# A change to a kernel

A Trainium2 kernel in raw Bass. Each change is traced through the code before it is run; then its result is given, and at the end why.

## The inputs

From the reference program:

~~~python
kernel_name = 'mk_adaln_ffn_d2_seqx_r8_380e8b'
~~~

The reference program's inputs, by name, type and shape:

~~~text
x: float32 [128, 32, 512]
cond_128: float32 [128, 128]
fside_S_0: float32 [32]
L0_cond_W0: float32 [128, 128]
L0_cond_b0: float32 [128]
L0_cond_W1: float32 [128, 128]
L0_cond_b1: float32 [128]
L0_cond_W2: float32 [128, 8]
L0_cond_b2: float32 [8]
L0_cond_weight: float32 [8, 32, 32, 1]
L0_cond_bias_k: float32 [8, 32]
L0_ffn_W_base: float32 [512, 512]
L0_ffn_b_base: float32 [512]
L0_ffn_lora_A: float32 [16, 8, 512]
L0_ffn_lora_B: float32 [16, 512, 8]
L0_ffn_router_W: float32 [16, 512]
L0_ffn_router_b: float32 [16]
L0_ffn_domain_prior: float32 [16]
L0_ffn_active: int32 [4]
L1_cond_weight: float32 [32, 8, 9]
L1_cond_c_weight: float32 [32, 128]
L1_ffn_base_W: float32 [512, 512]
L1_ffn_gate_W: float32 [28, 512]
L1_ffn_lora_A: float32 [28, 8, 512]
L1_ffn_lora_B: float32 [28, 512, 8]
~~~

## The kernel

This version passes the check below. Parts that the changes do not touch are left out, as marked.

~~~python
import numpy as np
import concourse.bass as bass
from concourse import mybir
from contextlib import ExitStack
P = 128
BATCH, CH, D = 128, 32, 512
BT = P // CH
NT = BATCH // BT
HC = D // P
NPH, NQ = 4, D // 4
GROUPS, GC, TAPS = 4, 8, 9
CG = BT * GROUPS
WIN = 12
KIM = WIN * GC
NQP = NQ + 2
E0, ACT0, R = 16, 4, 8
L0N = ACT0 * R
Z0N = L0N + ACT0
E1 = 28
L1N = E1 * R
H1N = L1N + E1
HB = L1N // 2
K1 = HB + 1
K0 = 3 * L0N + 5
MK = 8
SCALING = 2.0
EPS = 1e-12
UNROLL, LAG = 4, 2
C_COND, C_W0, C_W1, C_W2, C_B2, C_B0, C_B1, C_FS, C_CW = 0, 128, 256, 384, 392, 400, 401, 402, 403
C_END = C_CW + CH
class Tile:
    def __init__(self, i, c):
        self.i, self.c = i, c
    def __add__(self, n):
        return Tile(self.i, self.c + n)
    def n(self):
        return self.c if self.i is None else self.i * UNROLL + self.c
    def mod(self, m):
        return self.c % m
    def over(self, m):
        return self.c // m if self.i is None else self.i * (UNROLL // m) + self.c // m
    def live(self):
        return self.i is not None or 0 <= self.c < NT
def steps(engine, step, first, last, loop_from, loops):
    for c in range(first, loop_from):
        step(Tile(None, c))
    with engine.Fori(0, loops) as i:
        for u in range(UNROLL):
            step(Tile(i, loop_from + u))
    for c in range(loop_from + loops * UNROLL, last + 1):
        step(Tile(None, c))
def build(nc, x, pack, kw, experts, router, active, b_base, w0, w1, a1, b1, wc, out):
    f32, f32r, i32, u32 = mybir.dt.float32, mybir.dt.float32r, mybir.dt.int32, mybir.dt.uint32
    ALU = mybir.AluOpType
    ACT = mybir.ActivationFunctionType
    X = mybir.AxisListType.X
    ctx = ExitStack()
    with ctx:
        def sb(name, shape, dt=f32):
            return ctx.enter_context(nc.sbuf_tensor(name, shape, dt))
        def pb(name):
            return ctx.enter_context(nc.psum_tensor(name, [P, 512], f32))
        def sem(name):
            return ctx.enter_context(nc.semaphore(name))
        scratch = nc.dram_tensor("x1_scratch", (NT, P, NPH, NQP), f32, kind="Internal").ap()
# ... lines 66 to 76 left out
        w0_hi = sb("w0_hi", [P, HC, Z0N + D], f32r)
        w0_lo = sb("w0_lo", [P, HC, Z0N + D], f32r)
        w1_hi = sb("w1_hi", [P, HC, D], f32r)
        w1_lo = sb("w1_lo", [P, HC, D], f32r)
        a1_hi = sb("a1_hi", [P, HC, H1N], f32r)
        a1_lo = sb("a1_lo", [P, HC, H1N], f32r)
        b0_round = sb("b0_round", [K0, D], f32r)
        b0_stack = sb("b0_stack", [K0, D], f32r)
        b1_hi = sb("b1_hi", [K1, 2, D], f32r)
        b1_lo = sb("b1_lo", [K1, 2, D], f32r)
        mix = sb("mix", [P, NT, P])
        ident = sb("ident", [P, P])
# ... lines 89 to 103 left out
        a0_sum = sb("a0_sum", [P, Z0N])
# ... lines 105 to 115 left out
        beta0 = sb("beta0", [P, NT])
        beta1 = sb("beta1", [P, NT])
        beta5 = sb("beta5", [P, NT, 5])
# ... lines 119 to 136 left out
        g0t = sb("g0t", [K0, P], f32r)
        x1 = sb("x1", [P, 4, NPH, NQP])
        win = sb("win", [KIM, 2, CG, NQ])
        cv = sb("cv", [P, D])
        c1_hi = sb("c1_hi", [P, NPH, P], f32r)
        c1_lo = sb("c1_lo", [P, NPH, P], f32r)
# ... lines 143 to 154 left out
        g1 = sb("g1", [P, 2, K1])
        g1t_hi = sb("g1t_hi", [K1, 2, P], f32r)
        g1t_lo = sb("g1t_lo", [K1, 2, P], f32r)
        y_sb = sb("y_sb", [P, 2, D])
        p_y0ab = ctx.enter_context(nc.psum_tensor("p_y0ab", [P, 2 * 512], f32))
        p_y0a, p_y0b = p_y0ab[:, 0:512], p_y0ab[:, 512:1024]
        p_c0, p_g = pb("p_c0"), pb("p_g")
        p_cv, p_c1, p_h1, p_y1 = pb("p_cv"), pb("p_c1"), pb("p_h1"), pb("p_y1")
        p_g1t = p_g[0:K1, 0:2 * P].rearrange("p (a n) -> p a n", a=2)
        p_g0t = p_g[0:K0, 2 * P:3 * P]
        NY = D // 2
# ... lines 166 to 172 left out
        y_stored = [sem(f"y_stored{n}") for n in range(2)]
        zeroed_id, ident_done, ones_done, picks_zeroed = sem("zeroed_id"), sem("ident_done"), sem("ones_done"), sem("picks_zeroed")
        picks_done, iotas_done, mix_zeroed, x1_padded = sem("picks_done"), sem("iotas_done"), sem("mix_zeroed"), sem("x1_padded")
        g1_padded, lomask_0, lomask_1, lomask_2, lomask_done = sem("g1_padded"), sem("lomask_0"), sem("lomask_1"), sem("lomask_2"), sem("lomask_done")
# ... lines 177 to 180 left out
        beta1_mm, beta1_done, beta0_mm, beta0_done = sem("beta1_mm"), sem("beta1_done"), sem("beta0_mm"), sem("beta0_done")
        mix_mm, mix_act_done, mix_dve_done = sem("mix_mm"), sem("mix_act_done"), sem("mix_dve_done")
        w0_pairs_done, w0_sum_done, w1_pairs_done, w1_sum_done = sem("w0_pairs_done"), sem("w0_sum_done"), sem("w1_pairs_done"), sem("w1_sum_done")
        a1_pairs_done, a1_sum_done, a0_sum_done = sem("a1_pairs_done"), sem("a1_sum_done"), sem("a0_sum_done")
        iota_e_done, act8_done, sel_zeroed, sel_done, sel_r_done = sem("iota_e_done"), sem("act8_done"), sem("sel_zeroed"), sem("sel_done"), sem("sel_r_done")
        a0_mm, a0_hi_done, a0_lo_done = sem("a0_mm"), sem("a0_hi_done"), sem("a0_lo_done")
        w0_hi_done, w0_lo_done = sem("w0_hi_done"), sem("w0_lo_done")
        w1_hi_done, w1_lo_done = sem("w1_hi_done"), sem("w1_lo_done")
        a1_hi_done, a1_lo_done = sem("a1_hi_done"), sem("a1_lo_done")
        b0_mm, b0_round_done, b0_done = sem("b0_mm"), sem("b0_round_done"), sem("b0_done")
# ... lines 191 to 193 left out
        rs1_mm, rs1_done = sem("rs1_mm"), sem("rs1_done")
        beta5_ones, beta5_hi, beta5_lo, beta5_done = sem("beta5_ones"), sem("beta5_hi"), sem("beta5_lo"), sem("beta5_done")
        eps_done = sem("eps_done")
        cv_mm, cv_done = sem("cv_mm"), sem("cv_done")
        c0_mm, c0_hi_done, c0_lo_done = sem("c0_mm"), sem("c0_hi_done"), sem("c0_lo_done")
        z0_mm, z0_done, z0_nmax_done, z0_exp_done = sem("z0_mm"), sem("z0_done"), sem("z0_nmax_done"), sem("z0_exp_done")
        z0_rec_done, alpha_done, g0_done, g0_hi_done = sem("z0_rec_done"), sem("alpha_done"), sem("g0_done"), sem("g0_hi_done")
        g0_lo_done, g0_beta_done = sem("g0_lo_done"), sem("g0_beta_done")
        g0_tr, g0t_done, y0_mm, x1_done = sem("g0_tr"), sem("g0t_done"), sem("y0_mm"), sem("x1_done")
        c1_tr, c1_hi_done, c1_lo_done = sem("c1_tr"), sem("c1_hi_done"), sem("c1_lo_done")
        h1_mm, logits_done, h1_done, top_done, top_i_done, ntop_done = sem("h1_mm"), sem("logits_done"), sem("h1_done"), sem("top_done"), sem("top_i_done"), sem("ntop_done")
        top_f_done, t_exp_done, t_rec_done, prob_done = sem("top_f_done"), sem("t_exp_done"), sem("t_rec_done"), sem("prob_done")
        gate_a_done, gate_b_done, gate_done, g1_done, g1_beta_done = sem("gate_a_done"), sem("gate_b_done"), sem("gate_done"), sem("g1_done"), sem("g1_beta_done")
        g1_tr, g1t_hi_done, g1t_lo_done = sem("g1_tr"), sem("g1t_hi_done"), sem("g1t_lo_done")
        y1_mm, y_done = sem("y1_mm"), sem("y_done")
        x_v = x.rearrange("(t b) c h -> t (b c) h", b=BT)
        out_v = out.rearrange("(t b) c h -> t (b c) h", b=BT)
        windows = scratch.rearrange("t (a i) f q -> t (i f) a q", i=GC)
        block = ctx.enter_context(nc.Block())
        def after(eng, semaphore, tile, ahead=0):
            t = tile + ahead
            if t.live():
                eng.wait_ge(semaphore, t.n() + 1)
        def after_dma(eng, semaphores, tile, ahead=0, count=16):
            t = tile + ahead
            if t.live():
                m = len(semaphores)
                eng.wait_ge(semaphores[t.mod(m)], (t.over(m) + 1) * count)
        p_beta1, p_beta0, p_vrow, p_rs0 = p_c1[:, 0:NT], p_cv[:, 0:NT], p_g[:, 0:ACT0], p_c1[:, 0:Z0N]
        def mix_blocks(tiles, n, b):
            rows = slice(b * CH, (b + 1) * CH)
            return (mix[rows, tiles, b * CH + n:(b + 1) * CH:BT],
                    p_y0ab[n * CH:(n + 1) * CH, :].rearrange("p (m t b) -> p t b m", b=BT, t=NT)[:, tiles, b])
        MIX_PARTS = (slice(0, UNROLL), slice(UNROLL, NT))
        @block.sync
        def _(sp):
# ... lines 230 to 233 left out
            sp.dma_start(kw_sb[:], kw).then_inc(ld_kw, 16)
            sp.dma_start(w0_sb[:], w0.rearrange("p (c d) -> p c d", c=HC)).then_inc(ld_w0, 16)
            sp.dma_start(x_sb[:, 0, :], x_v[0]).then_inc(x_loaded[0], 16)
            sp.dma_start(a1_sb[:], a1.rearrange("p (c n) -> p c n", c=HC)).then_inc(ld_a1, 16)
            sp.dma_start(bb_sb[:], b_base).then_inc(ld_bb, 16)
            sp.dma_start(w1_sb[:], w1.rearrange("p (c d) -> p c d", c=HC)).then_inc(ld_w1, 16)
            sp.dma_start(x_sb[:, 1, :], x_v[1]).then_inc(x_loaded[1], 16)
            sp.dma_start(b1_sb[:], b1.rearrange("p (a d) -> p a d", a=2)).then_inc(ld_b1, 16)
            sp.dma_start(wc_sb[:], wc.rearrange("k (g n) -> k g n", g=GROUPS)).then_inc(ld_wc, 16)
            def step(s):
                if (s + -1).live():
                    v = s + -1
                    after_dma(sp, x1_stored, v)
                    after(sp, cv_mm, v, -2)
                    for j in range(WIN // NPH):
                        rows = slice(j * NPH * GC, (j + 1) * NPH * GC)
                        sp.dma_start(win[rows, v.mod(2)], windows[v.n()][:, :, j:j + NQ]).then_inc(win_loaded[v.mod(2)], 16)
                if (s + 2).live() and (s.i is not None or s.c >= 0):
                    after(sp, x1_done, s, -2)
                    sp.dma_start(x_sb[:, (s + 2).mod(4), :], x_v[(s + 2).n()]).then_inc(x_loaded[(s + 2).mod(4)], 16)
                if (s + -3).live():
                    v = s + -3
                    after(sp, y_done, v)
                    sp.dma_start(out_v[v.n()], y_sb[:, v.mod(2), :]).then_inc(y_stored[v.mod(2)], 16)
                if s.live():
                    after(sp, x1_done, s)
                    sp.dma_start(scratch[s.n()], x1[:, s.mod(4)]).then_inc(x1_stored[s.mod(4)], 16)
# ... lines 261 to 264 left out
        def _(pool):
# ... lines 266 to 294 left out
            def step(s):
                if s.live():
                    if s.i is None and s.c == 0:
                        pool.wait_ge(beta5_done, 1)
                    after(pool, g0_tr, s, -1)
                    pool.tensor_copy(g0s[:, 3 * L0N:K0], beta5[:, s.n(), :]).then_inc(g0_beta_done, 1)
                if s.i is None and s.c == 1:
                    pool.wait_ge(w1_hi_done, 1)
                    pool.tensor_tensor(w1_lo[:], w1_sb[:], w1_hi[:].bitcast(f32), ALU.subtract).then_inc(w1_lo_done, 1)
                if (s + -LAG).live():
                    v = s + -LAG
                    if v.i is None and v.c == 0:
                        pool.wait_ge(beta1_done, BT)
                    after(pool, g1_tr, v, -1)
                    pool.tensor_copy(g1[:, 1, HB:K1], beta1[:, bass.ds(v.n(), 1)]).then_inc(g1_beta_done, 1)
            steps(pool, step, 0, NT + 1, 3, 7)
        @block.scalar
        def _(act):
            act.wait_ge(eps_done, 1)
            nc.scalar.activation(vcol[:], vcol2[:], ACT.Ln).then_inc(vlog_done, 1)
            act.wait_ge(u1_mm, 1)
            nc.scalar.activation(m1[:], p_c0[:, 0:P], ACT.Gelu, bias=pack_sb[:, C_B0:C_B0 + 1]).then_inc(m1_done, 1)
            act.wait_ge(u2_mm, 1)
            nc.scalar.activation(m2[:], p_c0[:, 0:P], ACT.Gelu, bias=pack_sb[:, C_B1:C_B1 + 1]).then_inc(m2_done, 1)
            act.wait_ge(am_max_done, 1)
            nc.scalar.activation(am_exp[:], am[:], ACT.Exp, bias=am_max[:], accum_out=am_sum[:]).then_inc(am_exp_done, 1)
            act.wait_ge(ld_w0, 16)
            nc.scalar.copy(w0_hi[:, :, Z0N:Z0N + D], w0_sb[:]).then_inc(w0_hi_done, 1)
            act.wait_ge(mix_zeroed, 1)
            act.wait_ge(mix_mm, 1)
            for tiles in MIX_PARTS:
                for n in range(BT // 2):
                    for b in range(BT):
                        nc.scalar.copy(*mix_blocks(tiles, n, b)).then_inc(mix_act_done, 1)
            def step(s):
                if s.live():
                    after(act, z0_nmax_done, s)
                    nc.scalar.activation(z0_exp[:], z0[:, L0N:Z0N], ACT.Exp, bias=z0_nmax[:],
                                         accum_out=z0_sum[:]).then_inc(z0_exp_done, 1)
                if (s + -LAG).live():
                    after(act, cv_mm, s, -LAG)
                    nc.scalar.copy(cv[:], p_cv[:]).then_inc(cv_done, 1)
                if (s + 1).live():
                    t = s + 1
                    after(act, c0_mm, t)
                    nc.scalar.copy(c0_hi[:, t.mod(2), :], p_c0[:]).then_inc(c0_hi_done, 1)
                if s.i is None and s.c == 0:
                    act.wait_ge(b0_mm, 1)
                    nc.scalar.copy(b0_round[:], p_y1[0:K0, :]).then_inc(b0_round_done, 1)
                if s.live():
                    after(act, g0_tr, s)
                    nc.scalar.copy(g0t[:], p_g0t).then_inc(g0t_done, 1)
                if (s + -3).live():
                    after(act, g1_tr, s, -3)
                    nc.scalar.copy(g1t_hi[:], p_g1t).then_inc(g1t_hi_done, 1)
                if (s + -LAG).live():
                    after(act, c1_tr, s, -LAG)
                    nc.scalar.copy(c1_hi[:].rearrange("p r (a o) -> p a r o", o=GC),
                                   p_c1[:].rearrange("p (a r o) -> p a r o", r=NPH, o=GC)).then_inc(c1_hi_done, 1)
                if s.i is None and s.c == -1:
                    act.wait_ge(a0_mm, 1)
                    nc.scalar.copy(w0_hi[:, :, 0:Z0N], p_h1[:, 0:HC * Z0N].rearrange("p (c n) -> p c n", c=HC)).then_inc(a0_hi_done, 1)
                    act.wait_ge(ld_a1, 16)
                    nc.scalar.copy(a1_hi[:], a1_sb[:]).then_inc(a1_hi_done, 1)
                    act.wait_ge(ld_w1, 16)
                    nc.scalar.copy(w1_hi[:], w1_sb[:]).then_inc(w1_hi_done, 1)
                if s.i is None and s.c == 0:
                    for a in range(2):
                        act.wait_ge(b1_mm, a + 1)
                        nc.scalar.copy(b1_hi[:, a, :], (p_cv, p_h1)[a][0:K1, :]).then_inc(b1_hi_done, 1)
                if (s + -LAG).live():
                    after(act, ntop_done, s, -LAG)
                    nc.scalar.activation(t_exp[:], top[:, 0:2], ACT.Exp, bias=ntop[:],
                                         accum_out=t_sum[:]).then_inc(t_exp_done, 1)
            steps(act, step, -1, NT + 2, 3, 7)
        @block.vector
        def _(dve):
            V = nc.vector
# ... lines 373 to 380 left out
            V.memset(pick_rs1[:, HB:K1], 1.0).then_inc(picks_done, 1)
            V.memset(beta5[:, :, 3:5], 1.0).then_inc(beta5_ones, 1)
            dve.wait_ge(ld_rt, 16)
            V.tensor_scalar(vcol2[:], rt_sb[:, D + 1:D + 2], EPS, None, ALU.add).then_inc(eps_done, 1)
            dve.wait_ge(ld_act, 16)
            dve.wait_ge(iotas_done, 3)
# ... lines 387 to 394 left out
            dve.wait_ge(am_mm, 1)
            V.tensor_tensor(am[:], p_g[:, 0:MK], pack_sb[:, C_B2:C_B2 + MK], ALU.add).then_inc(am_done, 1)
            dve.wait_ge(am_done, 1)
            V.tensor_reduce(am_max[:], am[:], X, ALU.max, negate=True).then_inc(am_max_done, 1)
            dve.wait_ge(beta1_mm, 1)
            V.tensor_scalar(beta1[:], p_beta1, pack_sb[:, C_FS:C_FS + 1], None, ALU.add).then_inc(beta1_done, BT)
            dve.wait_ge(am_exp_done, 1)
            V.reciprocal(am_rec[:], am_sum[:]).then_inc(am_rec_done, 1)
# ... lines 403 to 407 left out
            dve.wait_ge(vlog_done, 1)
            V.tensor_tensor(vmat[:, 0:1], vcol[:], rt_sb[:, D:D + 1], ALU.add).then_inc(vcol2_done, 1)
            dve.wait_ge(vcol2_done, 1)
            V.tensor_copy(vmat[:, 1:P], vmat[:, 0:1].to_broadcast([E0, P - 1])).then_inc(vmat_done, 1)
            dve.wait_ge(w0_hi_done, 1)
            V.tensor_tensor(w0_lo[:, :, Z0N:Z0N + D], w0_sb[:], w0_hi[:, :, Z0N:Z0N + D].bitcast(f32),
                            ALU.subtract).then_inc(w0_lo_done, 1)
            dve.wait_ge(mix_zeroed, 1)
            dve.wait_ge(mix_mm, 1)
            for tiles in MIX_PARTS:
                for n in range(BT // 2, BT):
                    for b in range(BT):
                        V.tensor_copy(*mix_blocks(tiles, n, b)).then_inc(mix_dve_done, 1)
            def step(s):
                if s.live():
                    after(dve, z0_mm, s)
                    if s.i is None and s.c == 0:
                        dve.wait_ge(z_add_done, 1)
                    V.tensor_tensor(z0[:], p_y0a[:, 0:Z0N], z_add[:, s.n(), :], ALU.add).then_inc(z0_done, 1)
                    after(dve, z0_done, s)
                    V.tensor_reduce(z0_nmax[:], z0[:, L0N:Z0N], X, ALU.max, negate=True).then_inc(z0_nmax_done, 1)
                    after(dve, z0_exp_done, s)
                    V.reciprocal(z0_rec[:], z0_sum[:]).then_inc(z0_rec_done, 1)
# ... lines 431 to 439 left out
                    after(dve, g0_hi_done, s)
                    V.tensor_tensor(g0s[:, L0N:2 * L0N], g0[:], g0s[:, 0:L0N], ALU.subtract).then_inc(g0_lo_done, 1)
                if (s + 1).live():
                    t = s + 1
                    after(dve, c0_hi_done, t)
                    V.tensor_tensor(c0_lo[:, t.mod(2), :], p_c0[:], c0_hi[:, t.mod(2), :].bitcast(f32),
                                    ALU.subtract).then_inc(c0_lo_done, 1)
                if s.i is None and s.c == 0:
                    dve.wait_ge(b0_round_done, 1)
                    dve.wait_ge(lomask_done, 1)
                    V.scalar_tensor_tensor(b0_stack[:], b0_round[:].bitcast(f32), minus_lo_row[0:K0], p_y1[0:K0, :],
                                           ALU.mult, ALU.add).then_inc(b0_done, 1)
                if (s + -3).live():
                    after(dve, g1t_hi_done, s, -3)
                    V.tensor_tensor(g1t_lo[:], p_g1t, g1t_hi[:].bitcast(f32), ALU.subtract).then_inc(g1t_lo_done, 1)
                if (s + -LAG).live():
                    after(dve, c1_hi_done, s, -LAG)
                    V.tensor_tensor(c1_lo[:].rearrange("p r (a o) -> p a r o", o=GC),
                                    p_c1[:].rearrange("p (a r o) -> p a r o", r=NPH, o=GC),
                                    c1_hi[:].bitcast(f32).rearrange("p r (a o) -> p a r o", o=GC),
                                    ALU.subtract).then_inc(c1_lo_done, 1)
                if (s + -3).live():
                    v = s + -3
                    after(dve, y1_mm, v)
                    after_dma(dve, y_stored, v, -2)
                    V.tensor_tensor(y_sb[:, v.mod(2), :].rearrange("p (q f) -> p f q", f=NPH),
                                    p_y1[:].rearrange("p (f q) -> p f q", f=NPH), x1[:, v.mod(4), :, 1:1 + NQ],
                                    ALU.add).then_inc(y_done, 1)
                if s.live():
                    after(dve, y0_mm, s)
                    after_dma(dve, x1_stored, s, -4)
                    for n in range(2):
                        phases = slice(n * NPH // 2, (n + 1) * NPH // 2)
                        last = V.tensor_tensor(x1[:, s.mod(4), phases, 1:1 + NQ], p_y0[n].rearrange("p (f q) -> p f q", q=NQ),
                                               x_sb[:, s.mod(4), :].rearrange("p (q f) -> p f q", f=NPH)[:, phases, :], ALU.add)
                    last.then_inc(x1_done, 1)
                if s.i is None and s.c == -1:
                    dve.wait_ge(a0_mm, 1)
                    dve.wait_ge(a0_hi_done, 1)
                    V.tensor_reduce(a0_sum[:], p_h1[:, 0:HC * Z0N].rearrange("p (c n) -> p n c", c=HC), X, ALU.add).then_inc(a0_sum_done, 1)
                    V.tensor_tensor(w0_lo[:, :, 0:Z0N], p_h1[:, 0:HC * Z0N].rearrange("p (c n) -> p c n", c=HC),
                                    w0_hi[:, :, 0:Z0N].bitcast(f32), ALU.subtract).then_inc(a0_lo_done, 1)
                    dve.wait_ge(beta0_mm, 1)
                    V.tensor_copy(beta0[:], p_beta0).then_inc(beta0_done, 1)
                    dve.wait_ge(beta0_done, 1)
                    V.tensor_copy(beta5[:, :, 0].bitcast(f32r), beta0[:]).then_inc(beta5_hi, 1)
                    dve.wait_ge(beta5_hi, 1)
                    V.tensor_tensor(beta5[:, :, 1], beta0[:], beta5[:, :, 0], ALU.subtract).then_inc(beta5_lo, 1)
                    dve.wait_ge(beta5_lo, 1)
                    dve.wait_ge(beta5_ones, 1)
                    V.tensor_copy(beta5[:, :, 2], beta5[:, :, 0]).then_inc(beta5_done, 1)
                    dve.wait_ge(rs0_mm, 1)
                    V.tensor_copy(rs0[:], p_rs0).then_inc(rs0_done, 1)
                    dve.wait_ge(rs0_done, 1)
                    V.tensor_tensor(z_add[:], rs0[:].unsqueeze(1).to_broadcast([P, NT, Z0N]),
                                    beta0[:].unsqueeze(2).to_broadcast([P, NT, Z0N]), ALU.mult).then_inc(z_mul_done, 1)
                    dve.wait_ge(vrow_mm, 1)
                    V.tensor_copy(vrow[:], p_vrow).then_inc(vrow_done, 1)
                    dve.wait_ge(z_mul_done, 1)
                    dve.wait_ge(vrow_done, 1)
                    V.tensor_tensor(z_add[:, :, L0N:Z0N], z_add[:, :, L0N:Z0N],
                                    vrow[:].unsqueeze(1).to_broadcast([P, NT, ACT0]), ALU.add).then_inc(z_add_done, 1)
                    dve.wait_ge(a1_hi_done, 1)
                    V.tensor_tensor(a1_lo[:], a1_sb[:], a1_hi[:].bitcast(f32), ALU.subtract).then_inc(a1_lo_done, 1)
                if s.i is None and s.c == 0:
                    dve.wait_ge(rs1_mm, 1)
                    V.tensor_copy(rs1[:], p_c1[:, 0:H1N]).then_inc(rs1_done, 1)
                    for a in range(2):
                        dve.wait_ge(b1_hi_done, a + 1)
                        V.tensor_tensor(b1_lo[:, a, :], (p_cv, p_h1)[a][0:K1, :], b1_hi[:, a, :].bitcast(f32),
                                        ALU.subtract).then_inc(b1_lo_done, 1)
                if (s + -LAG).live():
                    v = s + -LAG
                    after(dve, h1_mm, v)
                    if v.i is None and v.c == 0:
                        dve.wait_ge(rs1_done, 1)
                        dve.wait_ge(beta1_done, BT)
                        dve.wait_ge(iota_e_done, 1)
                    beta = beta1[:, bass.ds(v.n(), 1)]
# ... lines 519 to 521 left out
                    V.scalar_tensor_tensor(h1[:, 0:L1N], rs1[:, 0:L1N], beta, p_h1[:, 0:L1N],
                                           ALU.mult, ALU.add).then_inc(h1_done, 1)
                    V.max(top[:], h1[:, L1N:H1N]).then_inc(top_done, 1)
                    after(dve, top_done, v)
                    V.tensor_scalar(ntop[:], top[:, 0:1], -1.0, None, ALU.mult).then_inc(ntop_done, 1)
                    V.max_index(top_i[:], top[:], h1[:, L1N:H1N]).then_inc(top_i_done, 1)
                    after(dve, top_i_done, v)
                    V.tensor_copy(top_f[:], top_i[:, 0:2]).then_inc(top_f_done, 1)
# ... lines 530 to 538 left out
                    after(dve, gate_b_done, v)
                    V.tensor_tensor(gate[:], gate_a[:], gate_b[:], ALU.add).then_inc(gate_done, 1)
                    after(dve, gate_done, v)
                    after(dve, h1_done, v)
                    after(dve, g1_tr, v, -1)
                    V.tensor_tensor(g1[:, :, 0:HB].rearrange("p a (e r) -> p a e r", r=R),
                                    h1[:, 0:L1N].rearrange("p (a e r) -> p a e r", a=2, r=R),
                                    gate[:].rearrange("p (a e) -> p a e", a=2).unsqueeze(3).to_broadcast([P, 2, E1 // 2, R]),
                                    ALU.mult).then_inc(g1_done, 1)
            dve.wait_ge(x1_padded, 2)
            steps(dve, step, -1, NT + 2, 3, 7)
        @block.tensor
        def _(pe):
            mm = nc.tensor.matmul
            def hi_passes(psum, operands, start):
                for n, (lhs_hi, _, rhs_hi, rhs_lo) in enumerate(operands):
                    mm(psum, lhs_hi, rhs_hi, start=start and n == 0, stop=False)
                    mm(psum, lhs_hi, rhs_lo, start=False, stop=False)
            def lo_passes(psum, operands, stop):
                for n, (_, lhs_lo, rhs_hi, _) in enumerate(operands):
                    last = mm(psum, lhs_lo, rhs_hi, start=False, stop=stop and n == len(operands) - 1)
                return last
            def active_rows(chunks):
                for c in chunks:
                    mm(p_h1[:, c * Z0N:c * Z0N + L0N], exp_sb[:, 0, c * P:(c + 1) * P], sel[:, 0:L0N], start=True, stop=True)
                    last = mm(p_h1[:, c * Z0N + L0N:(c + 1) * Z0N], rt_sb[:, c * P:(c + 1) * P], sel_r[:], start=True, stop=True)
                return last
            pe.wait_ge(ld_pack, 16)
            cond = pack_sb[:, C_COND:C_COND + BATCH]
            mm(p_c0[:, 0:P], pack_sb[:, C_W0:C_W0 + P], cond, start=True, stop=True).then_inc(u1_mm, 1)
            by_batch = [slice(b * CH, (b + 1) * CH) for b in range(BT)]
            for b in range(BT):
                last = mm(p_beta1[by_batch[b]], pack_sb[:, C_CW:C_CW + CH],
                          cond.rearrange("p (t b) -> p b t", b=BT)[:, b, :], start=True, stop=True)
            last.then_inc(beta1_mm, 1)
            pe.wait_ge(m1_done, 1)
            mm(p_c0[:, 0:P], pack_sb[:, C_W1:C_W1 + P], m1[:], start=True, stop=True).then_inc(u2_mm, 1)
            pe.wait_ge(m2_done, 1)
            mm(p_g[:, 0:MK], m2[:], pack_sb[:, C_W2:C_W2 + MK], start=True, stop=True).then_inc(am_mm, 1)
# ... lines 578 to 583 left out
            pe.wait_ge(att_done, 1)
            nc.tensor.transpose(p_g[0:MK, 0:BATCH], att[:], ident[:]).then_inc(att_t_mm, 1)
            pe.wait_ge(ld_kw, 16)
            pe.wait_ge(att_t_done, 1)
            for m in range(CH // BT):
                last = mm(p_y0ab[:, m * BATCH:(m + 1) * BATCH], kw_sb[:, m * BT * CH:(m + 1) * BT * CH], att_t[:],
                          start=True, stop=True)
            last.then_inc(mix_mm, 1)
            for b in range(BT):
                last = mm(p_beta0[by_batch[b]], kw_sb[:, CH * CH:CH * CH + CH],
                          att_t[:].rearrange("k (t b) -> k b t", b=BT)[:, b, :], start=True, stop=True)
            last.then_inc(beta0_mm, 1)
            active_rows(range(HC // 2, HC)).then_inc(a0_mm, 1)
            pe.wait_ge(vmat_done, 1)
            mm(p_vrow, vmat[:], sel_r[:], start=True, stop=True).then_inc(vrow_mm, 1)
            def step(s):
                c0_pairs = [(c0_hi[:, s.mod(2), c * P:(c + 1) * P], c0_lo[:, s.mod(2), c * P:(c + 1) * P]) for c in range(HC)]
                def other_half():
                    other = [(*c0_pairs[c], w0_hi[:, c, Z0N + NY:Z0N + D], w0_lo[:, c, Z0N + NY:Z0N + D]) for c in range(HC)]
                    hi_passes(p_y0[1], other, True)
                    lo_passes(p_y0[1], other, False)
                if s.live():
                    after(pe, c0_lo_done, s)
                if s.i is None and s.c == 0:
                    pe.wait_ge(w0_lo_done, 1)
                    pe.wait_ge(mix_act_done, BT * BT)
                    pe.wait_ge(mix_dve_done, BT * BT)
                    pe.wait_ge(a0_lo_done, 1)
                if s.live():
                    after(pe, x1_done, s, -1)
                    first = [(*c0_pairs[c], w0_hi[:, c, 0:Z0N + NY], w0_lo[:, c, 0:Z0N + NY]) for c in range(HC)]
                    hi_passes(p_y0a[:, 0:Z0N + NY], first, True)
                    lo_passes(p_y0a[:, 0:Z0N + NY], first, True).then_inc(z0_mm, 1)
                if (s + -LAG).live():
                    v = s + -LAG
                    after_dma(pe, win_loaded, v, 0, 16 * (WIN // NPH))
                    after(pe, cv_done, v, -1)
                    if v.i is None and v.c == 0:
                        pe.wait_ge(ld_wc, 16)
                        pe.wait_ge(b1_hi_done, 2)
                        pe.wait_ge(b1_lo_done, 2)
                    for g in range(GROUPS):
                        last = mm(p_cv[g * CH:(g + 1) * CH, :], wc_sb[:, g, :],
                                  win[:, v.mod(2)].rearrange("p (b g) q -> p g b q", g=GROUPS)[:, g], start=True, stop=True)
                    last.then_inc(cv_mm, 1)
                if (s + 1).live():
                    t = s + 1
                    after_dma(pe, x_loaded, t)
                    if t.i is None and t.c in (0, 1):
                        pe.wait_ge(mix_act_done, (t.c + 1) * BT * BT // 2)
                        pe.wait_ge(mix_dve_done, (t.c + 1) * BT * BT // 2)
                    after(pe, c0_lo_done, s)
                    for c in range(HC):
                        cols = slice(c * P, (c + 1) * P)
                        last = mm(p_c0[:, cols], x_sb[:, t.mod(4), cols], mix[:, t.n(), :], start=True, stop=True)
                    last.then_inc(c0_mm, 1)
                if s.i is None and s.c == -1:
                    pe.wait_ge(a0_sum_done, 1)
                    pe.wait_ge(beta1_done, BT)
                    mm(p_rs0, ones[:], a0_sum[:], start=True, stop=True).then_inc(rs0_mm, 1)
                    mm(p_y1[0:K0, :], sel[:], exp_sb[:, 1, :], start=True, stop=False)
                if s.i is None and s.c == 0:
                    pe.wait_ge(w0_sum_done, 1)
                    pe.wait_ge(picks_done, 3)
                    pe.wait_ge(ld_bb, 16)
                    mm(p_y1[0:K0, :], pick_rs0[:], w0_sum[:], start=False, stop=False)
                    mm(p_y1[0:K0, :], pick_bias[:], bb_sb[:], start=False, stop=True).then_inc(b0_mm, 1)
                if (s + -LAG).live():
                    v = s + -LAG
                    after(pe, cv_done, v)
                    after(pe, c1_lo_done, v, -1)
                    if v.i is None and v.c == 0:
                        pe.wait_ge(rs1_done, 1)
                    for b in range(BT):
                        cols = slice(b * P, (b + 1) * P)
                        last = nc.tensor.transpose(p_c1[:, cols], cv[:, cols], ident[:])
                    last.then_inc(c1_tr, 1)
                if (s + -3).live():
                    v = s + -3
                    after(pe, g1_done, v)
                    after(pe, g1_beta_done, v)
                    after(pe, g1t_lo_done, v, -1)
                    after(pe, g0t_done, s, -1)
                    if v.i is None and v.c == 0:
                        pe.wait_ge(g1_padded, 1)
                    for a in range(2):
                        last = nc.tensor.transpose(p_g1t[:, a, :], g1[:, a, :], ident[:])
                    last.then_inc(g1_tr, 1)
                if s.live() and not (s + -LAG).live():
                    other_half()
                if s.live():
                    after(pe, g0_lo_done, s)
                    after(pe, g0_beta_done, s)
                    after(pe, g0t_done, s, -1)
                    if s.i is None and s.c == 0:
                        pe.wait_ge(vrow_done, 1)
                    nc.tensor.transpose(p_g0t, g0s[:], ident[:]).then_inc(g0_tr, 1)
                if s.live() and (s + -LAG).live():
                    other_half()
                if (s + -3).live():
                    ranks = [(g1t_hi[:, a, :], g1t_lo[:, a, :], b1_hi[:, a, :], b1_lo[:, a, :]) for a in range(2)]
                    after(pe, g1t_hi_done, s, -3)
                    hi_passes(p_y1[:], ranks, False)
                    after(pe, g1t_lo_done, s, -3)
                    lo_passes(p_y1[:], ranks, True).then_inc(y1_mm, 1)
                if s.i is None and s.c == 0:
                    pe.wait_ge(a1_sum_done, 1)
                    pe.wait_ge(rs0_done, 1)
                    mm(p_c1[:, 0:H1N], ones[:], a1_sum[:], start=True, stop=True).then_inc(rs1_mm, 1)
                if s.live():
                    after(pe, g0t_done, s)
                    if s.i is None and s.c == 0:
                        pe.wait_ge(b0_done, 1)
                    mm(p_y0[0], g0t[:], b0_stack[:, 0:NY], start=False, stop=True, skip_group_check=True)
                    last = mm(p_y0[1], g0t[:], b0_stack[:, NY:D], start=False, stop=True)
                    last.then_inc(y0_mm, 1)
                if s.i is None and s.c == 0:
                    pe.wait_ge(ld_b1, 16)
                    pe.wait_ge(beta0_done, 1)
                    mm(p_cv[0:K1, :], ident[0:HB, 0:K1], b1_sb[:, 0, :], start=True, stop=True).then_inc(b1_mm, 1)
                    pe.wait_ge(w1_sum_done, 1)
                    mm(p_h1[0:K1, :], ident[0:HB, 0:K1], b1_sb[:, 1, :], start=True, stop=False)
                    mm(p_h1[0:K1, :], pick_rs1[:], w1_sum[:], start=False, stop=True).then_inc(b1_mm, 1)
                if (s + -LAG).live():
                    v = s + -LAG
                    lows = [(c1_hi[:, c, :], c1_lo[:, c, :], a1_hi[:, c, :], a1_lo[:, c, :]) for c in range(HC)]
                    full = [(c1_hi[:, c, :], c1_lo[:, c, :], w1_hi[:, c, :], w1_lo[:, c, :]) for c in range(HC)]
                    after(pe, c1_hi_done, v)
                    if v.i is None and v.c == 0:
                        pe.wait_ge(a1_lo_done, 1)
                    after(pe, h1_done, v, -1)
                    hi_passes(p_h1[:, 0:H1N], lows, True)
                    after(pe, c1_lo_done, v)
                    lo_passes(p_h1[:, 0:H1N], lows, True).then_inc(h1_mm, 1)
                    after(pe, y_done, v, -1)
                    if v.i is None and v.c == 0:
                        pe.wait_ge(b0_done, 1)
                        pe.wait_ge(w1_lo_done, 1)
                    hi_passes(p_y1[:], full, True)
                    lo_passes(p_y1[:], full, False)
            steps(pe, step, -1, NT + 2, 3, 7)
def by_phase(a):
    return np.ascontiguousarray(a.reshape(*a.shape[:-1], NQ, NPH).swapaxes(-1, -2)).reshape(a.shape)
def lay_out(i):
    f = np.float32
    pack = np.zeros((P, C_END), f)
# ... lines 730 to 736 left out
    pack[:, C_FS] = np.tile(i["fside_S_0"], BT)
# ... lines 738 to 759 left out
def kernel(**inputs):
    import concourse.bacc as bacc
    from concourse.bass_utils import run_bass_kernel_spmd
    arrays = lay_out({k: np.asarray(v) for k, v in inputs.items()})
    nc = bacc.Bacc("TRN2", target_bir_lowering=False, num_devices=1)
    args = {n: nc.dram_tensor(f"in_{n}", a.shape, mybir.dt.from_np(a.dtype), kind="ExternalInput").ap()
            for n, a in arrays.items()}
    out = nc.dram_tensor("out", (BATCH, CH, D), mybir.dt.float32, kind="ExternalOutput").ap()
    build(nc, out=out, **args)
    r = run_bass_kernel_spmd(nc, [{f"in_{n}": a for n, a in arrays.items()}], core_ids=[0])
    return r.results[0]["out"]
~~~

## The check

Each version is built for the chip and then run in the instruction-level simulator with its race detector on. The run must end, and the outputs must be finite and agree with the reference within bounds. A version can fail by a data race, a semaphore race, a deadlock, NaN or inf, wrong values, a read of memory that it has not written, or a refusal by the build. The simulator fills memory that was never written with NaN and refuses most reads of bytes that still belong to an earlier tile.

## Change 1, to the kernel above

~~~diff
--- before.py
+++ after.py
@@ -210,6 +210,10 @@
         out_v = out.rearrange("(t b) c h -> t (b c) h", b=BT)
         windows = scratch.rearrange("t (a i) f q -> t (i f) a q", i=GC)
         block = ctx.enter_context(nc.Block())
+        def is_last(tile):
+            return tile.i is None and tile.c == NT - 1
+        def y1_bank(tile):
+            return p_c0[:] if is_last(tile) else p_y1[:]
         def after(eng, semaphore, tile, ahead=0):
             t = tile + ahead
             if t.live():
@@ -326,14 +330,16 @@
                 for n in range(BT // 2):
                     for b in range(BT):
                         nc.scalar.copy(*mix_blocks(tiles, n, b)).then_inc(mix_act_done, 1)
+            act.wait_ge(a0_mm, 1)
+            nc.scalar.copy(w0_hi[:, :, 0:Z0N], p_h1[:, 0:HC * Z0N].rearrange("p (c n) -> p c n", c=HC)).then_inc(a0_hi_done, 1)
             def step(s):
+                if (s + -LAG).live():
+                    after(act, cv_mm, s, -LAG)
+                    nc.scalar.copy(cv[:], p_cv[:]).then_inc(cv_done, 1)
                 if s.live():
                     after(act, z0_nmax_done, s)
                     nc.scalar.activation(z0_exp[:], z0[:, L0N:Z0N], ACT.Exp, bias=z0_nmax[:],
                                          accum_out=z0_sum[:]).then_inc(z0_exp_done, 1)
-                if (s + -LAG).live():
-                    after(act, cv_mm, s, -LAG)
-                    nc.scalar.copy(cv[:], p_cv[:]).then_inc(cv_done, 1)
                 if (s + 1).live():
                     t = s + 1
                     after(act, c0_mm, t)
@@ -341,9 +347,6 @@
                 if s.i is None and s.c == 0:
                     act.wait_ge(b0_mm, 1)
                     nc.scalar.copy(b0_round[:], p_y1[0:K0, :]).then_inc(b0_round_done, 1)
-                if s.live():
-                    after(act, g0_tr, s)
-                    nc.scalar.copy(g0t[:], p_g0t).then_inc(g0t_done, 1)
                 if (s + -3).live():
                     after(act, g1_tr, s, -3)
                     nc.scalar.copy(g1t_hi[:], p_g1t).then_inc(g1t_hi_done, 1)
@@ -351,9 +354,10 @@
                     after(act, c1_tr, s, -LAG)
                     nc.scalar.copy(c1_hi[:].rearrange("p r (a o) -> p a r o", o=GC),
                                    p_c1[:].rearrange("p (a r o) -> p a r o", r=NPH, o=GC)).then_inc(c1_hi_done, 1)
+                if s.live():
+                    after(act, g0_tr, s)
+                    nc.scalar.copy(g0t[:], p_g0t).then_inc(g0t_done, 1)
                 if s.i is None and s.c == -1:
-                    act.wait_ge(a0_mm, 1)
-                    nc.scalar.copy(w0_hi[:, :, 0:Z0N], p_h1[:, 0:HC * Z0N].rearrange("p (c n) -> p c n", c=HC)).then_inc(a0_hi_done, 1)
                     act.wait_ge(ld_a1, 16)
                     nc.scalar.copy(a1_hi[:], a1_sb[:]).then_inc(a1_hi_done, 1)
                     act.wait_ge(ld_w1, 16)
@@ -418,7 +422,27 @@
                 for n in range(BT // 2, BT):
                     for b in range(BT):
                         V.tensor_copy(*mix_blocks(tiles, n, b)).then_inc(mix_dve_done, 1)
+            dve.wait_ge(a0_mm, 1)
+            dve.wait_ge(a0_hi_done, 1)
+            V.tensor_reduce(a0_sum[:], p_h1[:, 0:HC * Z0N].rearrange("p (c n) -> p n c", c=HC), X, ALU.add).then_inc(a0_sum_done, 1)
+            V.tensor_tensor(w0_lo[:, :, 0:Z0N], p_h1[:, 0:HC * Z0N].rearrange("p (c n) -> p c n", c=HC),
+                            w0_hi[:, :, 0:Z0N].bitcast(f32), ALU.subtract).then_inc(a0_lo_done, 1)
+            dve.wait_ge(beta0_mm, 1)
+            V.tensor_copy(beta0[:], p_beta0).then_inc(beta0_done, 1)
+            dve.wait_ge(beta0_done, 1)
+            V.tensor_copy(beta5[:, :, 0].bitcast(f32r), beta0[:]).then_inc(beta5_hi, 1)
+            dve.wait_ge(beta5_hi, 1)
+            V.tensor_tensor(beta5[:, :, 1], beta0[:], beta5[:, :, 0], ALU.subtract).then_inc(beta5_lo, 1)
+            dve.wait_ge(beta5_lo, 1)
+            dve.wait_ge(beta5_ones, 1)
+            V.tensor_copy(beta5[:, :, 2], beta5[:, :, 0]).then_inc(beta5_done, 1)
             def step(s):
+                def output(v):
+                    after(dve, y1_mm, v)
+                    after_dma(dve, y_stored, v, -2)
+                    V.tensor_tensor(y_sb[:, v.mod(2), :].rearrange("p (q f) -> p f q", f=NPH),
+                                    y1_bank(v).rearrange("p (f q) -> p f q", f=NPH), x1[:, v.mod(4), :, 1:1 + NQ],
+                                    ALU.add).then_inc(y_done, 1)
                 if s.live():
                     after(dve, z0_mm, s)
                     if s.i is None and s.c == 0:
@@ -458,13 +482,8 @@
                                     p_c1[:].rearrange("p (a r o) -> p a r o", r=NPH, o=GC),
                                     c1_hi[:].bitcast(f32).rearrange("p r (a o) -> p a r o", o=GC),
                                     ALU.subtract).then_inc(c1_lo_done, 1)
-                if (s + -3).live():
-                    v = s + -3
-                    after(dve, y1_mm, v)
-                    after_dma(dve, y_stored, v, -2)
-                    V.tensor_tensor(y_sb[:, v.mod(2), :].rearrange("p (q f) -> p f q", f=NPH),
-                                    p_y1[:].rearrange("p (f q) -> p f q", f=NPH), x1[:, v.mod(4), :, 1:1 + NQ],
-                                    ALU.add).then_inc(y_done, 1)
+                if (s + -3).live() and not is_last(s + -LAG):
+                    output(s + -3)
                 if s.live():
                     after(dve, y0_mm, s)
                     after_dma(dve, x1_stored, s, -4)
@@ -474,20 +493,6 @@
                                                x_sb[:, s.mod(4), :].rearrange("p (q f) -> p f q", f=NPH)[:, phases, :], ALU.add)
                     last.then_inc(x1_done, 1)
                 if s.i is None and s.c == -1:
-                    dve.wait_ge(a0_mm, 1)
-                    dve.wait_ge(a0_hi_done, 1)
-                    V.tensor_reduce(a0_sum[:], p_h1[:, 0:HC * Z0N].rearrange("p (c n) -> p n c", c=HC), X, ALU.add).then_inc(a0_sum_done, 1)
-                    V.tensor_tensor(w0_lo[:, :, 0:Z0N], p_h1[:, 0:HC * Z0N].rearrange("p (c n) -> p c n", c=HC),
-                                    w0_hi[:, :, 0:Z0N].bitcast(f32), ALU.subtract).then_inc(a0_lo_done, 1)
-                    dve.wait_ge(beta0_mm, 1)
-                    V.tensor_copy(beta0[:], p_beta0).then_inc(beta0_done, 1)
-                    dve.wait_ge(beta0_done, 1)
-                    V.tensor_copy(beta5[:, :, 0].bitcast(f32r), beta0[:]).then_inc(beta5_hi, 1)
-                    dve.wait_ge(beta5_hi, 1)
-                    V.tensor_tensor(beta5[:, :, 1], beta0[:], beta5[:, :, 0], ALU.subtract).then_inc(beta5_lo, 1)
-                    dve.wait_ge(beta5_lo, 1)
-                    dve.wait_ge(beta5_ones, 1)
-                    V.tensor_copy(beta5[:, :, 2], beta5[:, :, 0]).then_inc(beta5_done, 1)
                     dve.wait_ge(rs0_mm, 1)
                     V.tensor_copy(rs0[:], p_rs0).then_inc(rs0_done, 1)
                     dve.wait_ge(rs0_done, 1)
@@ -545,6 +550,8 @@
                                     h1[:, 0:L1N].rearrange("p (a e r) -> p a e r", a=2, r=R),
                                     gate[:].rearrange("p (a e) -> p a e", a=2).unsqueeze(3).to_broadcast([P, 2, E1 // 2, R]),
                                     ALU.mult).then_inc(g1_done, 1)
+                if is_last(s + -LAG):
+                    output(s + -3)
             dve.wait_ge(x1_padded, 2)
             steps(dve, step, -1, NT + 2, 3, 7)
         @block.tensor
@@ -602,20 +609,7 @@
                     other = [(*c0_pairs[c], w0_hi[:, c, Z0N + NY:Z0N + D], w0_lo[:, c, Z0N + NY:Z0N + D]) for c in range(HC)]
                     hi_passes(p_y0[1], other, True)
                     lo_passes(p_y0[1], other, False)
-                if s.live():
-                    after(pe, c0_lo_done, s)
-                if s.i is None and s.c == 0:
-                    pe.wait_ge(w0_lo_done, 1)
-                    pe.wait_ge(mix_act_done, BT * BT)
-                    pe.wait_ge(mix_dve_done, BT * BT)
-                    pe.wait_ge(a0_lo_done, 1)
-                if s.live():
-                    after(pe, x1_done, s, -1)
-                    first = [(*c0_pairs[c], w0_hi[:, c, 0:Z0N + NY], w0_lo[:, c, 0:Z0N + NY]) for c in range(HC)]
-                    hi_passes(p_y0a[:, 0:Z0N + NY], first, True)
-                    lo_passes(p_y0a[:, 0:Z0N + NY], first, True).then_inc(z0_mm, 1)
-                if (s + -LAG).live():
-                    v = s + -LAG
+                def conv(v):
                     after_dma(pe, win_loaded, v, 0, 16 * (WIN // NPH))
                     after(pe, cv_done, v, -1)
                     if v.i is None and v.c == 0:
@@ -626,6 +620,62 @@
                         last = mm(p_cv[g * CH:(g + 1) * CH, :], wc_sb[:, g, :],
                                   win[:, v.mod(2)].rearrange("p (b g) q -> p g b q", g=GROUPS)[:, g], start=True, stop=True)
                     last.then_inc(cv_mm, 1)
+                def transpose_c1(v):
+                    after(pe, cv_done, v)
+                    after(pe, c1_lo_done, v, -1)
+                    if v.i is None and v.c == 0:
+                        pe.wait_ge(rs1_done, 1)
+                    for b in range(BT):
+                        cols = slice(b * P, (b + 1) * P)
+                        last = nc.tensor.transpose(p_c1[:, cols], cv[:, cols], ident[:])
+                    last.then_inc(c1_tr, 1)
+                def transpose_g1(v):
+                    after(pe, g1_done, v)
+                    after(pe, g1_beta_done, v)
+                    after(pe, g1t_lo_done, v, -1)
+                    after(pe, g0t_done, s, -1)
+                    if v.i is None and v.c == 0:
+                        pe.wait_ge(g1_padded, 1)
+                    for a in range(2):
+                        last = nc.tensor.transpose(p_g1t[:, a, :], g1[:, a, :], ident[:])
+                    last.then_inc(g1_tr, 1)
+                def low_rank_1(v):
+                    ranks = [(g1t_hi[:, a, :], g1t_lo[:, a, :], b1_hi[:, a, :], b1_lo[:, a, :]) for a in range(2)]
+                    after(pe, g1t_hi_done, v)
+                    hi_passes(y1_bank(v), ranks, False)
+                    after(pe, g1t_lo_done, v)
+                    lo_passes(y1_bank(v), ranks, True).then_inc(y1_mm, 1)
+                def lows_1(v):
+                    lows = [(c1_hi[:, c, :], c1_lo[:, c, :], a1_hi[:, c, :], a1_lo[:, c, :]) for c in range(HC)]
+                    after(pe, c1_hi_done, v)
+                    after(pe, h1_done, v, -1)
+                    if v.i is None and v.c == 0:
+                        pe.wait_ge(a1_lo_done, 1)
+                    hi_passes(p_h1[:, 0:H1N], lows, True)
+                    after(pe, c1_lo_done, v)
+                    lo_passes(p_h1[:, 0:H1N], lows, True).then_inc(h1_mm, 1)
+                def base_1(v, between=lambda: None):
+                    full = [(c1_hi[:, c, :], c1_lo[:, c, :], w1_hi[:, c, :], w1_lo[:, c, :]) for c in range(HC)]
+                    if v.i is None and v.c == 0:
+                        pe.wait_ge(b0_done, 1)
+                        pe.wait_ge(w1_lo_done, 1)
+                    elif not is_last(v):
+                        after(pe, y_done, v, -1)
+                    hi_passes(y1_bank(v), full, True)
+                    between()
+                    lo_passes(y1_bank(v), full, False)
+                if s.live():
+                    after(pe, c0_lo_done, s)
+                if s.i is None and s.c == 0:
+                    pe.wait_ge(w0_lo_done, 1)
+                    pe.wait_ge(mix_act_done, BT * BT)
+                    pe.wait_ge(mix_dve_done, BT * BT)
+                    pe.wait_ge(a0_lo_done, 1)
+                if s.live():
+                    after(pe, x1_done, s, -1)
+                    first = [(*c0_pairs[c], w0_hi[:, c, 0:Z0N + NY], w0_lo[:, c, 0:Z0N + NY]) for c in range(HC)]
+                    hi_passes(p_y0a[:, 0:Z0N + NY], first, True)
+                    lo_passes(p_y0a[:, 0:Z0N + NY], first, True).then_inc(z0_mm, 1)
                 if (s + 1).live():
                     t = s + 1
                     after_dma(pe, x_loaded, t)
@@ -648,44 +698,24 @@
                     pe.wait_ge(ld_bb, 16)
                     mm(p_y1[0:K0, :], pick_rs0[:], w0_sum[:], start=False, stop=False)
                     mm(p_y1[0:K0, :], pick_bias[:], bb_sb[:], start=False, stop=True).then_inc(b0_mm, 1)
+                if (s + -3).live() and not is_last(s + -3):
+                    transpose_g1(s + -3)
                 if (s + -LAG).live():
-                    v = s + -LAG
-                    after(pe, cv_done, v)
-                    after(pe, c1_lo_done, v, -1)
-                    if v.i is None and v.c == 0:
-                        pe.wait_ge(rs1_done, 1)
-                    for b in range(BT):
-                        cols = slice(b * P, (b + 1) * P)
-                        last = nc.tensor.transpose(p_c1[:, cols], cv[:, cols], ident[:])
-                    last.then_inc(c1_tr, 1)
-                if (s + -3).live():
-                    v = s + -3
-                    after(pe, g1_done, v)
-                    after(pe, g1_beta_done, v)
-                    after(pe, g1t_lo_done, v, -1)
-                    after(pe, g0t_done, s, -1)
-                    if v.i is None and v.c == 0:
-                        pe.wait_ge(g1_padded, 1)
-                    for a in range(2):
-                        last = nc.tensor.transpose(p_g1t[:, a, :], g1[:, a, :], ident[:])
-                    last.then_inc(g1_tr, 1)
-                if s.live() and not (s + -LAG).live():
+                    transpose_c1(s + -LAG)
+                if s.live():
                     other_half()
-                if s.live():
                     after(pe, g0_lo_done, s)
                     after(pe, g0_beta_done, s)
                     after(pe, g0t_done, s, -1)
                     if s.i is None and s.c == 0:
                         pe.wait_ge(vrow_done, 1)
                     nc.tensor.transpose(p_g0t, g0s[:], ident[:]).then_inc(g0_tr, 1)
-                if s.live() and (s + -LAG).live():
-                    other_half()
-                if (s + -3).live():
-                    ranks = [(g1t_hi[:, a, :], g1t_lo[:, a, :], b1_hi[:, a, :], b1_lo[:, a, :]) for a in range(2)]
-                    after(pe, g1t_hi_done, s, -3)
-                    hi_passes(p_y1[:], ranks, False)
-                    after(pe, g1t_lo_done, s, -3)
-                    lo_passes(p_y1[:], ranks, True).then_inc(y1_mm, 1)
+                if (s + -LAG).live() and is_last(s + -LAG):
+                    lows_1(s + -LAG)
+                    low_rank_1(s + -3)
+                    base_1(s + -LAG, lambda: transpose_g1(s + -LAG))
+                elif (s + -3).live():
+                    low_rank_1(s + -3)
                 if s.i is None and s.c == 0:
                     pe.wait_ge(a1_sum_done, 1)
                     pe.wait_ge(rs0_done, 1)
@@ -704,23 +734,12 @@
                     pe.wait_ge(w1_sum_done, 1)
                     mm(p_h1[0:K1, :], ident[0:HB, 0:K1], b1_sb[:, 1, :], start=True, stop=False)
                     mm(p_h1[0:K1, :], pick_rs1[:], w1_sum[:], start=False, stop=True).then_inc(b1_mm, 1)
-                if (s + -LAG).live():
-                    v = s + -LAG
-                    lows = [(c1_hi[:, c, :], c1_lo[:, c, :], a1_hi[:, c, :], a1_lo[:, c, :]) for c in range(HC)]
-                    full = [(c1_hi[:, c, :], c1_lo[:, c, :], w1_hi[:, c, :], w1_lo[:, c, :]) for c in range(HC)]
-                    after(pe, c1_hi_done, v)
-                    if v.i is None and v.c == 0:
-                        pe.wait_ge(a1_lo_done, 1)
-                    after(pe, h1_done, v, -1)
-                    hi_passes(p_h1[:, 0:H1N], lows, True)
-                    after(pe, c1_lo_done, v)
-                    lo_passes(p_h1[:, 0:H1N], lows, True).then_inc(h1_mm, 1)
-                    after(pe, y_done, v, -1)
-                    if v.i is None and v.c == 0:
-                        pe.wait_ge(b0_done, 1)
-                        pe.wait_ge(w1_lo_done, 1)
-                    hi_passes(p_y1[:], full, True)
-                    lo_passes(p_y1[:], full, False)
+                if (s + -LAG).live() and not is_last(s + -LAG):
+                    lows_1(s + -LAG)
+                if (s + -1).live():
+                    conv(s + -1)
+                if (s + -LAG).live() and not is_last(s + -LAG):
+                    base_1(s + -LAG)
             steps(pe, step, -1, NT + 2, 3, 7)
 def by_phase(a):
     return np.ascontiguousarray(a.reshape(*a.shape[:-1], NQ, NPH).swapaxes(-1, -2)).reshape(a.shape)
~~~

### Trace

1. The diff, hunk by hunk.
 - `is_last`, `y1_bank`: tile 31 uses bank `p_c0` instead of `p_y1`.
 - ACT preamble: the `w0_hi[:, :, 0:Z0N]` copy from `p_h1` moves before the steps.
 - ACT step: the `cv` copy goes first; the `g0t` copy (bank `p_g`) moves from before `g1t_hi` to after `c1_hi`.
 - DVE: the a0/beta0/beta5 block moves to the preamble. `output(v)` is a helper, delayed to the step's end when `s-2` is tile 31.
 - PE: helpers are defined. `conv` becomes `conv(s-1)`, late in the step. `transpose_g1` precedes `transpose_c1`, and `other_half` always precedes the `g0_tr` transpose. Tile 31 gets its own order, with `transpose_g1(31)` inside `base_1(31)`.

2. Ranges. BT=4, NT=32. `steps(..., -1, 34, 3, 7)` gives -1..2, then 3..30 looped, then 31..34. `is_last` needs `tile.i is None`. Tile 31 as `s-2` occurs at s=33 and as `s-3` at s=34, both after the loop. At s=33, `s-3` is 30. Indices are consistent.

3. Preamble moves. ACT waits `a0_mm`, which PE posts before its first step. PE needs `mix_mm` and `beta0_mm` operands first, then `active_rows`; the visible ACT and DVE producers stand earlier in their streams. DVE waits `a0_hi_done`, now also in ACT's preamble. `beta5` columns 3:5 are guarded by `beta5_ones`. No cycle appears here. Parts of these preambles are left out, but nothing printed contradicts the order.

4. `conv(s-1)`. Is `win` loaded in time without a cycle? At s=1, conv(0) waits `win_loaded[0]`, 48. SP at step 1 waits `x1_stored` of tile 0, stored at SP step 0 after `x1_done`, which follows `y0_mm(0)` of PE step 0. In a middle trip s=10, conv(9) follows `y0_mm(10)`; SP needs `x1_done(9)`, and before it `y_done(6)`, fed by `y1_mm(6)` of PE step 9. All are earlier. The last is conv(31) at s=32. No cycle.

5. Does the ACT copy into single-buffered `cv` overwrite what a transpose still reads? ACT waits `cv_mm(v)`. PE issues `transpose_c1(v-1)` in step v+1, before `conv(v)` in the same step, and the Trainium skill (TensorE page) says matmuls complete in program order. So `cv_mm(v)` covers the read. `p_cv` is protected by `after(pe, cv_done, v, -1)`. At v=0 the `b1_hi_done` and `b1_lo_done` waits of 2 free `p_cv`, and they precede lows_1(0) at s=2 for `p_h1`. This closes.

6. Tile 31. At s=33: lows_1(31), low_rank_1(30) into `p_y1`, base_1(31) into `p_c0`. Is `p_c0` free? Its last reader is `c0_lo(31)`, awaited by PE at s=31 with `after(pe, c0_lo_done, s)`. `transpose_g1(31)` waits `g1_done(31)`; DVE reaches it after `h1_mm(31)`, and `output(30)` comes after that, so DVE does not block on `y1_mm(30)` too soon. `y1_mm(30)` is posted before base_1 in any case. low_rank_1(31) at s=34 continues the group in `p_c0`; the transposes between go to `p_g`, another bank, so the accumulation bits stay. `output(31)` reads `p_c0` through `y1_bank`. Correct.

7. `base_1(v)` waits `y_done(v-1)`, produced in DVE step v+2 from `y1_mm(v-1)` of PE step v+2, issued earlier. For v=0 `p_y1` is freed by `b0_done`. Closed.

8. ACT order: cv, z0_exp, c0_hi, g1t_hi, c1_hi, g0t. PE order: z0, c0, g1_tr, c1_tr, other_half, g0_tr, low_rank_1. PE waits `g1t_lo_done` after g0_tr and `g0t_done` before the y0 group. Each need is met by an earlier item; no deadlock.

9. Bank `p_g`. `p_g1t = p_g[0:K1, 0:2 * P]` and `p_g0t = p_g[0:K0, 2 * P:3 * P]`: K1=113, K0=101, columns 0..255 and 256..383 of one 2 KiB bank, sharing all four quadrants. Before the change, ACT did `after(act, g0_tr, s)` and the `g0t` copy first, then `g1t_hi` from `p_g1t`. So g0_tr(s) was complete before ACT read `p_g1t`, and DVE's g1t_lo followed `g1t_hi_done`.

10. After the change, is g0_tr(s) still ordered against the read by `nc.scalar.copy(g1t_hi[:], p_g1t)`? Take s=10. ACT waits only `g1_tr` of tile 7, posted by PE early in step 10. PE then issues transpose_c1(8), other_half, and `nc.tensor.transpose(p_g0t, g0s[:], ident[:])`. Its waits are `g0_lo_done(10)`, `g0_beta_done(10)`, `g0t_done(9)`. `g0_lo_done(10)` is a DVE item that stands before g1t_lo(7) and depends on z0_exp(10), which ACT issues before g1t_hi(7). `g0_beta_done(10)` depends on `g0_tr(9)` and Pool's earlier steps. `g0t_done(9)` is a step earlier. transpose_c1(8) waits `cv_done(8)`, at the top of ACT step 10, and `c1_lo_done(7)`, from step 9. None implies `g1t_hi_done(7)` or `g1t_lo_done(7)`. A few g0 lines on DVE are left out, but they precede DVE's own g1t_hi wait.

11. The other direction: ACT no longer waits `g0_tr(10)` before g1t_hi(7). So a TensorE write and a ScalarE read of one bank and quadrants are unordered. DVE's `V.tensor_tensor(g1t_lo[:], p_g1t, ...)` is likewise unordered with g0_tr(10). The Trainium skill's PSUM page says such accesses collide even at disjoint columns.

12. A further pair: ACT's g0t(10) read follows c1_hi, which does not wait for `g1t_lo_done(7)`, so ACT and DVE may read `p_g` together; the same page counts read against read. The kernel elsewhere guards by bank, as with `after(pe, g0t_done, s, -1)` before transpose_g1 and `vrow_done` before g0_tr, though the columns are disjoint. The first trip with both is s=3.

13. Weighing. Values, indices and progress hold. The fault is the lost order on bank `p_g`: g0_tr(s) against g1t_hi(s-3) and g1t_lo(s-3), from s=3 on. other_half puts 12 matmuls between, which may separate them in time, so detection is likely rather than certain if judged by actual overlap. The forecast is a PSUM bank conflict reported as a data race.

Verdict before the run: it fails with a data race (chance of passing: 32 in 100).

### Result

The version failed with a data race.

~~~text
PsumBankConflict: PSUM bank conflict (core 0): PE WRITE(p_g) and the earlier DVE READ(p_g) both use PSUM bank 3, partitions 0-31, and nothing orders them: the earlier instruction is DVE instruction #109 and engine PE is only synchronized with DVE instructions through #107.
Prior Instruction I-847 : DVE TensorTensor wait:S[g1t_hi_done]>=R[DVE_tmp_844] out=[dt.float32r@g1t_lo_set:[[256, 113], [1, 256]]] in=[dt.float32@p_g_set:[[512, 113], [1, 256]], dt.float32@g1t_hi_set:[[256, 113], [1, 256]]] op=AluOpType.subtract  update:S[g1t_lo_done]++1
Current Instruction I-1531 :  PE Matmult wait:S[g0t_done]>=R[PE_tmp_1469] out=[dt.float32@p_g_set+256:[[512, 101], [1, 128]]] in=[dt.float32@ident_set:[[128, 128], [1, 128]], dt.float32@g0s_set:[[101, 128], [1, 101]]] start_tensor_calc=True stop_tensor_calc=True is_transpose=True tile_size=(128, 128) tile_position=(0, 0)  update:S[g0_tr]++1
~~~

## Trying a fix

Steps 10 to 12 found it: in the message, I-847 is g1t_lo's DVE read of p_g and I-1531 is g0_tr's PE write, both in bank 3. Making g0_tr(s) wait for g1t_lo_done(s-3) orders both readers and, through g0_tr, the later g0t read, keeping the new ACT order.

~~~diff
--- before.py
+++ after.py
@@ -707,4 +707,5 @@
                     after(pe, g0_lo_done, s)
                     after(pe, g0_beta_done, s)
+                    after(pe, g1t_lo_done, s, -3)
                     after(pe, g0t_done, s, -1)
                     if s.i is None and s.c == 0:
~~~

The count g1t_lo_done(s-3) follows ACT's g1t_hi read and DVE's g1t_lo read, so neither overlaps g0_tr(s) or the g0t copy. The new risk is a cycle, but g1_tr(s-3) and c0_mm(s+1) precede the wait on PE, and neither reader needs g0_tr(s). Tiles before s=3 skip it. At s=33, transpose_g1(31) has its own waits. A second fault hidden in the reordered preamble or tail remains possible, though none shows. Chance of passing: 88 in 100.

The patched version passed the check.

The run confirms that the added wait orders g0_tr(s) after both reads of `p_g1t`; the patched version was not run on a chip. It cures the fault and keeps the change's order of work. It gives up the overlap of g0_tr(s) with the `g1t_hi` and `g1t_lo` copies. Moving the `g0t` copy back before `g1t_hi` on ACT would also order them, but would undo that part of the change.

## Why change 1 failed

The rule that decides the case is on the Trainium skill's PSUM page: two engines that use one bank and quadrant must be ordered, even at disjoint columns. Before the change, ACT waited for `g0_tr` and copied `g0t` ahead of `g1t_hi`, which put both reads of `p_g1t` after the write.

By the same page, a real overlap on a chip raises `PSUM_COLLISION` and can give wrong data. Whether this schedule overlaps there is not run.

The trace in hindsight. Steps 9 to 11 decided it, and they hold; step 11 includes the reported pair. The result settles step 13's doubt about actual overlap: the message objects because "nothing orders them", so the 12 matmuls of `other_half` (8 high, 4 low) give no protection.

The ACT g1t_hi read of step 11 and the ACT read beside the DVE read of step 12 are not named by the message. By the code both were unordered, and the patched version orders them: g0_tr(s) now follows g1t_lo(s-3), which follows g1t_hi(s-3), and g0t(s) follows g0_tr(s). Step 3 rested partly on left-out preamble lines, and step 10 partly on left-out g0 lines.

To carry over. When a copy out of PSUM is moved within one engine's order, list every access to its bank and quadrants that the moved wait used to order, including other columns and other engines' reads, and find a wait that still orders each.
